# A change to a kernel

A Trainium2 kernel in raw Bass. Each change is traced through the code before it is run; then its result is given, and at the end why.

## The inputs

From the reference program:

~~~python
kernel_name = 'mk_audio_tower_d2_tok_audfeat768_r4_f1310f'
~~~

The reference program's inputs, by name, type and shape:

~~~text
x: float32 [16, 512, 192]
L0_tok_w_qkv: float32 [576, 192]
L0_tok_b_qkv: float32 [576]
L0_tok_w_proj: float32 [192, 192]
L0_tok_b_proj: float32 [192]
L0_attn_qkv_w: float32 [576, 192]
L0_attn_qkv_b: float32 [576]
L0_attn_qkv_B: float32 [576, 192]
L0_attn_proj_w: float32 [192, 192]
L0_attn_proj_b: float32 [192]
L0_attn_proj_B: float32 [192, 192]
L0_ffn_ln1_g: float32 [192]
L0_ffn_ln1_b: float32 [192]
L0_ffn_qkv_w: float32 [192, 576]
L0_ffn_proj_w: float32 [192, 192]
L0_ffn_proj_b: float32 [192]
L0_ffn_ln2_g: float32 [192]
L0_ffn_ln2_b: float32 [192]
L0_ffn_gate_w: float32 [192, 8]
L0_ffn_gate_b: float32 [8]
L0_ffn_w1: float32 [8, 192, 768]
L0_ffn_b1: float32 [8, 768]
L0_ffn_w2: float32 [8, 768, 192]
L0_ffn_b2: float32 [8, 192]
L1_attn_w_qkv: float32 [576, 192]
L1_attn_w_proj: float32 [192, 192]
L1_attn_b_proj: float32 [192]
L1_ffn_w1: float32 [768, 192]
L1_ffn_b1: float32 [768]
L1_ffn_w2: float32 [192, 768]
L1_ffn_b2: float32 [192]
~~~

## The kernel

This version passes the check below. Parts that the changes do not touch are left out, as marked.

~~~python
from contextlib import ExitStack
import numpy as np
import concourse.bass as bass
from concourse import mybir
from concourse.alu_op_type import AluOpType as ALU
ACT = mybir.ActivationFunctionType
F32 = mybir.dt.float32
BF16 = mybir.dt.bfloat16
I32 = mybir.dt.int32
U32 = mybir.dt.uint32
X = mybir.AxisListType.X
P = 128
B = 16
N_IN = 512
C = 192
HEADS = 12
HD = C // HEADS
STRIDE = 4
# ... lines 19 to 21 left out
GROUPS = 3
# ... lines 23 to 26 left out
TG = 512
# ... lines 28 to 30 left out
OT_REG = 0.1
SINKHORN_ITERS = 10
DIAG_VAL = 1000.0
Q_EPS = 1e-8
# ... lines 35 to 58 left out
OFFSET = {}
# ... lines 60 to 64 left out
def build(nc, x, packed, w1, w2, out):
    with ExitStack() as ctx:
# ... lines 67 to 69 left out
        def shared(name):
            part, _, stage = name.partition("_")
# ... lines 72 to 76 left out
        def after(name, n):
            return sem(name), n + B * shared(name)[1]
        def sem(name):
            name = shared(name)[0]
            if name not in sems:
                sems[name] = ctx.enter_context(nc.semaphore(name))
            return sems[name]
        ps = [ctx.enter_context(nc.psum_tensor(f"ps{s}", [P, 4, 512], F32)) for s in range(STREAMS)]
        consts = sb("consts", [P, PACKED])
        def const(name):
            at, rows, cols = OFFSET[name]
# ... lines 88 to 91 left out
        identb = sb("identb", [P, P], BF16)
        diag_off = sb("diag_off", [P, GROUPS, P], BF16)
        diag_one = sb("diag_one", [P, P])
# ... lines 95 to 118 left out
        neg_reg = sb("neg_reg", [P, 1])
# ... lines 120 to 127 left out
        bufs = []
# ... lines 129 to 178 left out
        def dve_stats(dve, part, s, n, keep):
            b = bufs[s]
            nc.vector.bn_stats(b.stats[:, 0:6], b.t1).then_inc(sem(f"{part}_stats"), 1)
            nc.vector.tensor_copy(keep, b.t1).then_inc(sem(f"{part}_kept"), 1)
            dve.wait_ge(*after(f"{part}_stats", n))
            nc.vector.tensor_scalar(allstats[:, bass.ds(n - 1, 1), :].rearrange("p o c -> p (o c)"),
                                    b.stats[:, 0:6], 1.0, None, ALU.mult).then_inc(sem(f"{part}_mv"), 1)
        def rsqrt_steps(y, v, t):
            yield lambda: nc.vector.tensor_scalar(y.bitcast(I32), v.bitcast(I32), -0.5, 1597463007.0,
                                                  ALU.mult, ALU.add)
            for _ in range(3):
                yield lambda: nc.vector.tensor_tensor(t, y, y, ALU.mult)
                yield lambda: nc.vector.scalar_tensor_tensor(out=t, in0=t, scalar=-0.5, in1=v, op0=ALU.mult,
                                                             op1=ALU.mult)
                yield lambda: nc.vector.scalar_tensor_tensor(out=y, in0=t, scalar=1.5, in1=y, op0=ALU.add,
                                                             op1=ALU.mult)
        def dve_normalize(dve, pre, s, n, src, dst):
            nc.vector.tensor_scalar(dst, src, meanvar[:, bass.ds(n - 1, 1), 0:1].rearrange("p o c -> p (o c)"),
                                    rstd[:, bass.ds(n - 1, 1)], ALU.subtract, ALU.mult).then_inc(
                                        sem(f"{pre}_xn"), 1)
        def pe_turn(pe, wait, done, s, n, src, bank):
            pe.wait_ge(*after(wait, n))
            for c in range(2):
                last = nc.tensor.transpose(ps[s][0:HC, bank, c * P:(c + 1) * P],
                                           src[:, c * HC:(c + 1) * HC], ident[:, :])
            last.then_inc(sem(done), 1)
        def act_turned(act, wait, done, s, n, dst, bank, gain=None, bias=None):
            act.wait_ge(*after(wait, n))
            if gain is None:
                nc.scalar.activation(dst, ps[s][0:HC, bank, 0:2 * P].rearrange("p (c n) -> p c n", c=2),
                                     ACT.Copy).then_inc(sem(done), 1)
                return
            for c in range(2):
                last = nc.scalar.activation(dst[:, c, :], ps[s][0:HC, bank, c * P:(c + 1) * P], ACT.Identity,
                                            bias=bias[:, c:c + 1], scale=gain[:, c:c + 1])
            last.then_inc(sem(done), 1)
        def at_pe_qkv(pe, pre, s, n, w):
            pe.wait_ge(*after(f"{pre}_xT", n))
            xT = bufs[s].xT
            for c in range(2):
                nc.tensor.matmul(ps[s][:, 0, 0:2 * C], xT[:, c, 0:P], w[:, c, 0:2 * C],
                                 start=(c == 0), stop=(c == 1))
            for c in range(2):
                last = nc.tensor.matmul(ps[s][:, 1, 0:C], xT[:, c, 0:P], w[:, c, 2 * C:3 * C],
                                        start=(c == 0), stop=(c == 1))
            last.then_inc(sem(f"{pre}_qkv"), 1)
        def dve_split_v(dve, pre, s, n):
            b = bufs[s]
            nc.vector.tensor_copy(b.v_hi, b.v_ext[:, 0:HEADS, :]).then_inc(sem(f"{pre}_vhi"), 1)
            dve.wait_ge(*after(f"{pre}_vhi", n))
            nc.vector.tensor_tensor(b.v_lo, b.v_ext[:, 0:HEADS, :], b.v_hi, ALU.subtract)
        def at_dve_qkv(dve, pre, s, n, bias):
            b = bufs[s]
            dve.wait_ge(*after(f"{pre}_qkv", n))
            qk = ps[s][:, 0, 0:2 * C].rearrange("p (h d) -> p h d", d=HD)
            v = ps[s][:, 1, 0:C].rearrange("p (h d) -> p h d", d=HD)
            if bias is None:
                nc.vector.tensor_copy(b.qk_pad[:, 0:2 * HEADS, 0:HD], qk)
                last = nc.vector.tensor_copy(b.v_ext[:, 0:HEADS, 0:HD], v)
            else:
                bv = bias.rearrange("p (h d) -> p h d", d=HD)
                nc.vector.tensor_tensor(b.qk_pad[:, 0:2 * HEADS, 0:HD], qk, bv[:, 0:2 * HEADS, :], ALU.add)
                last = nc.vector.tensor_tensor(b.v_ext[:, 0:HEADS, 0:HD], v, bv[:, 2 * HEADS:, :], ALU.add)
# ... lines 242 to 244 left out
        def at_pe_turn_qk(pe, pre, s, n):
            pe.wait_ge(*after(f"{pre}_pad", n))
            b = bufs[s]
            for g in range(2 * GROUPS):
# ... lines 249 to 251 left out
        def at_act_qk(act, pre, s, n):
            b = bufs[s]
            act.wait_ge(*after(f"{pre}_qkturned", n))
            flat = ps[s][:, 0:2, :].rearrange("p b n -> p (b n)")
            nc.scalar.activation(b.kT[:, :, 0, :], flat[:, GROUPS * P:2 * GROUPS * P].rearrange(
                "p (g n) -> p g n", g=GROUPS), ACT.Copy)
            nc.scalar.activation(b.qT, flat[:, 0:GROUPS * P].rearrange("p (g n) -> p g n", g=GROUPS),
# ... lines 259 to 264 stand in the diff
        def score_view(s):
            return ps[s][:, :, 0:GROUPS * P].rearrange("p j (g k) -> p j g k", g=GROUPS)
        def at_pe_scores(pe, pre, s, n):
            b = bufs[s]
            pe.wait_ge(*after(f"{pre}_qkT", n))
            for h in HEAD_ORDER:
                g, r = h // 4, 32 * (h % 4)
                last = nc.tensor.matmul(ps[s][:, h % 4, g * P:(g + 1) * P], b.qT[r:r + HD, g, :],
                                        b.kT[r:r + HD, g, 0, :], start=True, stop=True)
            last.then_inc(sem(f"{pre}_scores"), 1)
        def dve_softmax_shift(dve, wait, pre, s, n, sc, a, g, keys):
            b = bufs[s]
            dve.wait_ge(*after(wait, n))
            for k in range(a):
                last = nc.vector.tensor_reduce(b.mx[:, k * g:(k + 1) * g], sc[:, k], X, ALU.max)
# ... lines 280 to 282 left out
            for k in range(a):
                last = nc.vector.tensor_tensor(p4[:, k], sc[:, k],
                                               b.mx[:, k * g:(k + 1) * g].unsqueeze(2).to_broadcast([P, g, keys]),
                                               ALU.subtract)
            last.then_inc(sem(f"{pre}_shifted"), 1)
        def act_exp(act, pre, s, n):
            act.wait_ge(*after(f"{pre}_shifted", n))
            nc.scalar.activation(bufs[s].p, bufs[s].p, ACT.Exp, scale=SCALE).then_inc(sem(f"{pre}_probs"), 1)
# ... lines 291 to 296 left out
        def act_probs(act, pre, s, n):
            act.wait_ge(*after(f"{pre}_pturned", n))
            nc.scalar.activation(bufs[s].pT[:, 0:8 * P],
                                 ps[s][:, 0:2, :].rearrange("p b n -> p (b n)"),
                                 ACT.Copy).then_inc(sem(f"{pre}_pT_a"), 1)
        def dve_probs(dve, pre, s, n):
            dve.wait_ge(*after(f"{pre}_pturned", n))
            nc.vector.tensor_copy(bufs[s].pT[:, 8 * P:12 * P], ps[s][:, 2, :]).then_inc(sem(f"{pre}_pT_b"), 1)
# ... lines 305 to 308 left out
        def at_dve_probs(dve, pre, s, n):
            dve.wait_ge(*after(f"{pre}_pT_hi", n))
            nc.vector.tensor_tensor(bufs[s].pT_lo, ps[s][:, 0:3, :].rearrange("p b n -> p (b n)"),
                                    bufs[s].pT_hi, ALU.subtract).then_inc(sem(f"{pre}_pT_lo"), 1)
# ... lines 313 to 323 left out
        def dve_softmax_norm(dve, pre, s, n, at=0):
# ... lines 325 to 327 left out
            nc.vector.reciprocal(b.rec[:, :], o[:, :, HD]).then_inc(sem(f"{pre}_rec"), 1)
# ... lines 329 to 332 left out
        def pe_project(pe, pre, s, n, w):
            pe.wait_ge(*after(f"{pre}_onT", n))
            for c in range(2):
                last = nc.tensor.matmul(ps[s][:, 1, 0:C], bufs[s].onT[:, c, :], w[:, c, :],
                                        start=(c == 0), stop=(c == 1))
            last.then_inc(sem(f"{pre}_proj"), 1)
# ... lines 339 to 354 left out
        def _(sp):
            sp.dma_start(consts[:, :], packed[:, :]).then_inc(sem("consts_loaded"), 16)
            for s in range(STREAMS):
                sp.dma_start(bufs[s].xT, x[s]).then_inc(sem(f"tok_x{s}"), 16)
# ... lines 359 to 398 left out
        def _(pool):
            nc.gpsimd.memset(ident[:, :], 0.0).then_inc(sem("mask_zero"), 1)
            nc.gpsimd.memset(identb[:, :], 0.0).then_inc(sem("mask_zero"), 1)
            nc.gpsimd.memset(diag_off[:, :, :], 0.0).then_inc(sem("mask_zero"), 1)
            nc.gpsimd.memset(diag_one[:, :], 0.0).then_inc(sem("mask_zero"), 1)
# ... lines 404 to 436 left out
        def _(pe):
# ... lines 438 to 442 left out
            def tok_qk(s, n, dma):
                pe.wait_ge(sem(f"tok_x{s}"), dma)
                xT = bufs[s].xT
                for part in range(2):
                    o = tiles(s, 2 * part, STRIDE)
                    for t in range(STRIDE):
                        for c in range(2):
                            cols = slice(t, N_IN, STRIDE) if part == 0 else slice(t * P, (t + 1) * P)
# ... lines 451 to 453 left out
                    last.then_inc(sem(f"tok_{'qk'[part]}"), 1)
# ... lines 455 to 473 left out
            def tok_scores(s, n, half):
# ... lines 475 to 489 left out
                last.then_inc(sem(f"tok{half}_scores"), 1)
            def tok_pv(s, n, half):
                b = bufs[s]
                pe.wait_ge(*after(f"tok{half}_pT_a", n))
                pe.wait_ge(*after(f"tok{half}_pT_b", n))
                pT = b.pT.rearrange("p (l h n) -> p l h n", l=6, h=2)
# ... lines 496 to 504 left out
                last.then_inc(sem(f"tok{half}_pv" if half == 0 else "tok_pv"), 1)
            with pe.Fori(0, B - STREAMS + 1, STREAMS) as i:
# ... lines 507 to 515 left out
                both(lambda s, n: pe_project(pe, "tok", s, n, tok_pw), i + 1)
                pe.wait_ge(sem("tok_h"), i + STREAMS)
            for pre, w, pw in (("at", chunks("at_w"), chunks("at_pw")), ("ff", chunks("ff_w"), chunks("ff_pw"))):
                with pe.Fori(0, B - STREAMS + 1, STREAMS) as i:
                    both(lambda s, n: pe_turn(pe, f"{pre}_xn", f"{pre}_xturned", s, n, bufs[s].xn, 0), i + 1)
# ... lines 521 to 525 left out
                    both(lambda s, n: pe_turn(pe, f"{pre}_on", f"{pre}_oturned", s, n, bufs[s].on, 0), i + 1)
                    both(lambda s, n: pe_project(pe, pre, s, n, pw), i + 1)
            with pe.Fori(0, B - STREAMS + 1, STREAMS) as i:
                both(lambda s, n: pe_turn(pe, "ff2_xn", "ff2_xturned", s, n, bufs[s].xn, 0), i + 1)
                def gate(s, n):
                    pe.wait_ge(*after("ff2_xT", n))
                    for c in range(2):
                        last = nc.tensor.matmul(ps[s][:, 1, 0:EXPERTS], bufs[s].xT[:, c, 0:P],
# ... lines 534 to 537 left out
            with pe.Fori(0, B - STREAMS + 1, STREAMS) as i:
# ... lines 539 to 542 left out
                def bias2(s, n):
                    pe.wait_ge(*after("moe_cwT", n))
                    nc.tensor.matmul(ps[s][:, 1, 0:C], bufs[s].onT[0:EXPERTS, 0, :], const("b2"),
# ... lines 546 to 549 left out
            with pe.Fori(0, EXPERTS - 1, 2) as e:
                for k in range(2):
                    pe.wait_ge(sem(f"moe_w1_{k}"), e * 8 + 16)
                    pe.wait_ge(sem(f"moe_w2_{k}"), e * 8 + 16)
                    for g in range(NG):
                        moe_up(pe, e, k, g)
                        if g > 0:
# ... lines 557 to 588 stand in the diff
                if it == 0:
                    pe.wait_ge(*after("l1_kernel_lo", n))
                else:
                    pe.wait_ge(sem("l1_xlo"), halfs(n, it - 1))
                for k in range(HEADS):
                    for part in (b.hi, b.lo):
                        last = nc.tensor.matmul(ps[s][:, 3, SUMS + 2 * k:SUMS + 2 * k + 2],
                                                part[:, k * P:(k + 1) * P], b.x_parts[:, k, :],
                                                start=(part is b.hi), stop=(part is b.lo))
                last.then_inc(sem("l1_sums"), 1)
            def l1_turn_u(s, n):
# ... lines 600 to 608 stand in the diff
            def l1_turn_max(s, n):
                pe.wait_ge(*after("l1_rowmax", n))
                nc.tensor.transpose(ps[s][0:HEADS, 3, 0:P], bufs[s].stats12, ident[:, :]).then_inc(
                    sem("l1_maxturned"), 1)
            def l1_spread_max(s, n):
# ... lines 614 to 660 stand in the diff
            p0 = ps[0]
            pe.wait_ge(sem("q_wmax"), 1)
            for c in range(2):
                last = nc.tensor.transpose(p0[0:HC, 3, c * P:(c + 1) * P], wmax[:, c * HC:(c + 1) * HC], ident[:, :])
            last.then_inc(sem("q_wmaxturned"), 1)
# ... lines 666 to 678 left out
            for c in range(2):
                for m in range(HT):
                    nc.tensor.transpose(tb[0:HC, c, m * P:(m + 1) * P], w1_q[:, m, c * HC:(c + 1) * HC],
                                        identb[:, :])
            for c in range(2):
                for m in range(HT):
                    last = nc.tensor.transpose(tb[:, 2 + m // 3, (m % 3) * C + c * HC:(m % 3) * C + (c + 1) * HC],
                                               w2_q[:, c, m * P:(m + 1) * P], identb[0:HC, 0:HC])
# ... lines 687 to 726 left out
        def _(act):
# ... lines 728 to 739 left out
            for pre in ("at", "ff"):
                with act.Fori(0, B - STREAMS + 1, STREAMS) as i:
                    gain, bias = (const("ln1_g"), const("ln1_b")) if pre == "ff" else (None, None)
                    both(lambda s, n: act_turned(act, f"{pre}_xturned", f"{pre}_xT", s, n,
                                                 bufs[s].xT[:, :, 0:P], 0, gain, bias), i + 1)
# ... lines 745 to 747 left out
                    both(lambda s, n: act_turned(act, f"{pre}_oturned", f"{pre}_onT", s, n, bufs[s].onT, 0), i + 1)
            with act.Fori(0, B - STREAMS + 1, STREAMS) as i:
                both(lambda s, n: act_turned(act, "ff2_xturned", "ff2_xT", s, n, bufs[s].xT[:, :, 0:P], 0,
                                             const("ln2_g"), const("ln2_b")), i + 1)
                def keep(s, n):
                    act.wait_ge(*after("ff2_xT", n))
                    for c in range(2):
                        last = nc.scalar.activation(featT[:, c, bass.ds((i + s) * P, P)],
                                                    bufs[s].xT[:, c, 0:P], ACT.Copy)
# ... lines 757 to 760 left out
            nc.scalar.activation(gw[:, :, 1:2], gw[:, :, 3:4], ACT.Exp).then_inc(sem("moe_gapexp"), 1)
            with act.Fori(0, B - STREAMS + 1, STREAMS) as i:
                def cwT(s, n):
                    act.wait_ge(*after("moe_cwturned", n))
                    nc.scalar.activation(bufs[s].onT[0:EXPERTS, 0, :], ps[s][0:EXPERTS, 0, 0:P],
# ... lines 766 to 768 left out
            with act.Fori(0, EXPERTS - 1, 2) as e:
                for k in range(2):
# ... lines 771 to 773 left out
                    for g in range(NG):
                        act.wait_ge(sem("moe_out"), e * B + k * B + g * 4 + 4)
                        for m in range(HT):
                            act.wait_ge(sem("moe_hidden"), e * (NG * HT) + k * NG * HT + g * HT + m + 1)
                            nc.scalar.activation(he[g % 2][:, m, :], ps[0][:, (g * HT + m) % 4, :], ACT.Gelu,
                                                 bias=b1cur[:, k, m:m + 1]).then_inc(
# ... lines 780 to 795 stand in the diff
                                     ACT.Copy).then_inc(sem("l1_uT"), 1)
            def probs(s, n):
                act.wait_ge(*after("l1_z", n))
                nc.scalar.activation(bufs[s].hi, bufs[s].pT, ACT.Exp).then_inc(sem("l1_probs_hi"), 1)
                act.wait_ge(*after("l1_probs_hi", n))
                nc.scalar.activation(bufs[s].pT, bufs[s].pT, ACT.Exp).then_inc(sem("l1_probs"), 1)
# ... lines 802 to 815 stand in the diff
                    act.wait_ge(*after("q_xturned", n))
                    for c in range(2):
                        last = nc.scalar.activation(featT[:, c, bass.ds((i + s) * P, P)],
                                                    ps[s][0:HC, 0, c * P:(c + 1) * P], ACT.Copy)
# ... lines 820 to 822 left out
            for g in range(NG):
                for m in range(HT):
                    k = g * HT + m
                    act.wait_ge(sem("q_up"), k + 1)
                    nc.scalar.activation(gelu_out[:, m, g * TG:(g + 1) * TG], ps[k % 8 // 4][:, k % 4, :],
                                         ACT.Gelu, bias=const("q_b1")[:, m:m + 1],
                                         scale=small[:, 48 + m:49 + m]).then_inc(sem("q_gelu"), 1)
        @block.vector
        def _(dve):
            for s in range(STREAMS):
                nc.vector.memset(bufs[s].qk_pad, 0.0).then_inc(sem("pads_ready"), 1)
                nc.vector.memset(bufs[s].v_ext, 1.0).then_inc(sem("pads_ready"), 1)
            nc.vector.memset(neg_reg[:, :], -1.0 / OT_REG).then_inc(sem("pads_ready"), 1)
# ... lines 836 to 843 left out
            def residual(pre, s, n, h, bias):
                dve.wait_ge(*after(f"{pre}_proj", n))
                nc.vector.tensor_tensor(bufs[s].t1, ps[s][:, 1, 0:C], bias, ALU.add).then_inc(sem(f"{pre}_biased"), 1)
                dve.wait_ge(*after(f"{pre}_biased", n))
                nc.vector.tensor_tensor(bufs[s].t1, h, bufs[s].t1, ALU.add).then_inc(sem(f"{pre}_h"), 1)
            tok_b = const("tok_b")
            def tok_pool(s, n):
                dve.wait_ge(*after("tok_q", n))
                q4 = ps[s][:, 0:2, :].rearrange("p b n -> p (b n)").rearrange("p (t n) -> p n t", t=STRIDE)
                nc.vector.tensor_reduce(bufs[s].xn, q4[:, 0:C, :], X, ALU.max).then_inc(sem("tok_pooled"), 1)
# ... lines 854 to 875 left out
            def tok_qT(s, n):
                dve.wait_ge(*after("tok_turned", n))
                nc.vector.tensor_copy(bufs[s].qT, ps[s][:, 3, 0:GROUPS * P].rearrange(
                    "p (g n) -> p g n", g=GROUPS)).then_inc(sem("tok_qT"), 1)
            with dve.Fori(0, B - STREAMS + 1, STREAMS) as i:
# ... lines 881 to 890 left out
                def tok_out(s, n):
                    dve.wait_ge(*after("tok_proj", n))
                    nc.vector.tensor_tensor(bufs[s].t1, ps[s][:, 1, 0:C], const("tok_pb"), ALU.add).then_inc(sem("tok_h"), 1)
# ... lines 894 to 896 left out
            def rstd_all(part):
                dve.wait_ge(*after(f"{part}_mv", B))
# ... lines 899 to 917 left out
            with dve.Fori(0, B - STREAMS + 1, STREAMS) as i:
                def own_residual(s, n):
                    nc.vector.tensor_scalar(bufs[s].t1, row(n),
                                            meanvar[:, bass.ds(n - 1, 1), 0:1].rearrange("p o c -> p (o c)"),
                                            rstd[:, bass.ds(n - 1, 1)], ALU.subtract, ALU.mult).then_inc(
# ... lines 923 to 927 left out
            with dve.Fori(0, B - STREAMS + 1, STREAMS) as i:
# ... lines 929 to 933 left out
                def ff_out(s, n):
# ... lines 935 to 937 left out
                    nc.vector.tensor_tensor(row(n), row(n), bufs[s].t1, ALU.add).then_inc(sem("ff_sum"), 1)
                both(ff_out, i + 1)
            rstd_all("n3")
            with dve.Fori(0, B - STREAMS + 1, STREAMS) as i:
                both(lambda s, n: dve_normalize(dve, "ff2", s, n, row(n, x3), bufs[s].xn), i + 1)
                def take_logits(s, n):
                    dve.wait_ge(*after("ff_logits", n))
                    nc.vector.tensor_tensor(logits[:, bass.ds(i + s, 1), :].rearrange("p o c -> p (o c)"),
                                            ps[s][:, 1, 0:EXPERTS], const("gate_b"), ALU.add).then_inc(
# ... lines 947 to 965 left out
            link(nc.vector.tensor_tensor(logits[:, :, :], ia, gidx[:, :, 1:2].to_broadcast([P, B, EXPERTS]),
                                         ALU.is_equal))
            link(nc.vector.tensor_tensor(cw[:, :, :], cw[:, :, :], gw[:, :, 2:3].to_broadcast([P, B, EXPERTS]),
                                         ALU.mult))
            link(nc.vector.tensor_tensor(logits[:, :, :], logits[:, :, :],
                                         gw[:, :, 1:2].to_broadcast([P, B, EXPERTS]), ALU.mult))
            nc.vector.tensor_tensor(cw[:, :, :], cw[:, :, :], logits[:, :, :], ALU.add).then_inc(sem("moe_cw"), 1)
            dve.wait_ge(sem("moe_cw"), 1)
            with dve.Fori(0, B - STREAMS + 1, STREAMS) as i:
# ... lines 975 to 979 left out
                def add_bias2(s, n):
                    dve.wait_ge(*after("moe_bias2", n))
                    nc.vector.tensor_tensor(row(n), row(n), ps[s][:, 1, 0:C], ALU.add).then_inc(
# ... lines 983 to 989 left out
            with dve.Fori(0, EXPERTS - 1, 2) as e:
                for k in range(2):
                    nc.vector.tensor_copy(cwcur[:, k, :].unsqueeze(2), cw[:, :, bass.ds(e + k, 1)]).then_inc(
                        sem("moe_cwcur"), 1)
                    dve.wait_ge(sem("moe_cwcur"), e + k + 1)
                    for t in range(B):
                        dve.wait_ge(sem("moe_out"), e * B + k * B + t + 1 + 8)
                        nc.vector.scalar_tensor_tensor(
                            out=hs[:, t, :], in0=ps[1][:, t % 4, 0:C], scalar=cwcur[:, k, t:t + 1],
                            in1=hs[:, t, :], op0=ALU.mult, op1=ALU.add).then_inc(sem("moe_added"), 1)
            dve.wait_ge(sem("moe_added"), EXPERTS * B + 4)
            nc.vector.memset(bufs[0].qk_pad, 0.0)
            nc.vector.memset(bufs[0].v_ext[:, 0:HEADS, :], 1.0)
            for t in range(B):
                nc.vector.bn_stats(allstats[:, t, :], hs[:, t, :]).then_inc(sem("n4_mv"), 1)
            rstd_all("n4")
# ... lines 1006 to 1014 stand in the diff
                                        ALU.add).then_inc(sem("l1_norm2"), 1)
# ... lines 1016 to 1048 stand in the diff
                dve.wait_ge(sem("l1_sums"), half_steps(n, it))
                nc.vector.tensor_reduce(b.n2, ps[s][:, 3, SUMS:SUMS + 2 * HEADS].rearrange(
                    "p (h k) -> p h k", k=2), X, ALU.add).then_inc(sem("l1_summed"), 1)
                dve.wait_ge(sem("l1_summed"), half_steps(n, it))
                if it < 2 * SINKHORN_ITERS - 1:
                    with nc.allow_low_precision(reason="the second part holds what this one leaves"):
                        nc.vector.reciprocal(b.x_parts[:, :, 0], b.n2)
                nc.vector.reciprocal(x, b.n2).then_inc(sem("l1_scaled"), 1)
                dve.wait_ge(sem("l1_scaled"), half_steps(n, it))
                if it < 2 * SINKHORN_ITERS - 1:
                    nc.vector.tensor_tensor(b.x_parts[:, :, 1], x, b.x_parts[:, :, 0],
                                            ALU.subtract).then_inc(sem("l1_xlo"), 1)
            def split_u(s, n):
                b = bufs[s]
                nc.vector.tensor_copy(b.u_parts[:, 0:HEADS], b.rec).then_inc(sem("l1_u0"), 1)
                dve.wait_ge(*after("l1_u0", n))
                nc.vector.tensor_tensor(b.nt, b.rec, b.u_parts[:, 0:HEADS], ALU.subtract).then_inc(
                    sem("l1_ur"), 1)
                dve.wait_ge(*after("l1_ur", n))
                nc.vector.tensor_copy(b.u_parts[:, HEADS:2 * HEADS], b.nt).then_inc(sem("l1_u1"), 1)
# ... lines 1069 to 1084 stand in the diff
                nc.vector.tensor_reduce(b.stats[0:HEADS, 0:1], ps[s][0:HEADS, 3, 0:P], X,
                                        ALU.max).then_inc(sem("l1_headmax"), 1)
                dve.wait_ge(*after("l1_headmax", n))
                nc.vector.reciprocal(b.stats[0:HEADS, 1:2], b.stats[0:HEADS, 0:1]).then_inc(
                    sem("l1_headrec"), 1)
# ... lines 1090 to 1108 stand in the diff
                dve_stats(dve, "n5", s, n, row(n))
            def l1_stage(post, half, pre):
                for it in range(2 * SINKHORN_ITERS):
                    if half:
                        rescale(*half, it)
# ... lines 1114 to 1145 stand in the diff
                both(lambda s, n: dve_normalize(dve, "q", s, n, row(n), bufs[s].xn), i + 1)
                dve.wait_ge(sem("q_featT"), i + STREAMS)
            dve.wait_ge(sem("q_featT"), B)
            A96 = slice(0, HC)
            hi2, lo2, abs2 = small[A96, 0:2], small[A96, 2:4], small[A96, 4:6]
# ... lines 1151 to 1154 left out
            def absmax(dst, src):
                return nc.vector.tensor_reduce(dst, src, X, ALU.max, apply_absolute_value=True)
            nc.vector.tensor_reduce(wmax, w1n.rearrange("p m n -> p n m"), X, ALU.max,
                                    apply_absolute_value=True).then_inc(sem("q_wmax"), 1)
            nc.vector.tensor_reduce(hi2, featT[:, :, :], X, ALU.max)
            link(nc.vector.tensor_reduce(lo2, featT[:, :, :], X, ALU.min))
# ... lines 1161 to 1163 left out
            link(nc.vector.tensor_reduce(wm2, ps[0][A96, 3, 0:2 * P].rearrange("p (c n) -> p c n", c=2), X, ALU.max))
            link(nc.vector.reciprocal(wm2, wm2))
            link(nc.vector.tensor_tensor(wm2, abs2, wm2, ALU.mult))
            for step in rsqrt_steps(abs2, wm2, pw2):
                link(step())
# ... lines 1169 to 1172 left out
            link(nc.vector.tensor_scalar(up2, up2, 1.0, None, ALU.add))
# ... lines 1174 to 1177 left out
            link(nc.vector.reciprocal(rc2, cs2))
# ... lines 1179 to 1183 left out
            def quant_range(pre, rows, at):
# ... lines 1185 to 1191 left out
                sc, lo, hi, rs = (small[:, at + k:at + k + 1] for k in (4, 5, 6, 10))
# ... lines 1193 to 1238 left out
            nc.vector.tensor_reduce(small[:, 30:31], small[:, 64:64 + NG], X, ALU.max).then_inc(sem("q_hmax"), 1)
            dve.wait_ge(sem("q_hmaxturned"), 1)
            nc.vector.tensor_reduce(small[0:1, 31:32], ps[0][0:1, 0, 0:P], X, ALU.max).then_inc(sem("q_hmaxone"), 1)
# ... lines 1242 to 1247 left out
            for g in range(NG):
                part = gelu_out[:, :, g * TG:(g + 1) * TG]
                link(nc.vector.tensor_scalar(part, part, rsh, ROUND, ALU.mult, ALU.add))
                nc.vector.tensor_scalar(hqs[g], part, ROUND, 127.0, ALU.subtract, ALU.min).then_inc(sem("q_hq"), 1)
# ... lines 1252 to 1265 left out
            nc.vector.tensor_tensor(hs[:, :, :], hs[:, :, :], oq, ALU.add).then_inc(sem("result"), 1)
# ... lines 1267 to 1291 left out
    for name, (at, n, cols) in OFFSET.items():
# ... lines 1293 to 1304 left out
~~~

## The check

Each version is built for the chip and then run in the instruction-level simulator with its race detector on. The run must end, and the outputs must be finite and agree with the reference within bounds. A version can fail by a data race, a semaphore race, a deadlock, NaN or inf, wrong values, a read of memory that it has not written, or a refusal by the build. The simulator fills memory that was never written with NaN and refuses most reads of bytes that still belong to an earlier tile.

## Change 1, to the kernel above

~~~diff
--- before.py
+++ after.py
@@ -259,6 +259,7 @@
                                  ACT.Copy).then_inc(sem(f"{pre}_qkT"), 1)
         HEAD_ORDER = [g * 4 + j for g in range(GROUPS) for j in range(4)]
         SUMS = 400
+        BANK_ORDER = (0, 2, 3, 1)
         TOK_PV = 300
         def place(h):
             return (h % 4) * GROUPS + h // 4
@@ -557,32 +558,30 @@
                             moe_down(pe, e, k, g - 1)
                     moe_down(pe, e, k, NG - 1)
             l1_w, l1_pw = chunks("l1_w"), chunks("l1_pw")
-            def l1_qv(s, n):
-                pe.wait_ge(*after("l1_xT", n))
-                for part in range(2):
-                    for c in range(2):
-                        last = nc.tensor.matmul(ps[s][:, 2, part * C:(part + 1) * C], bufs[s].xT[:, c, 0:P],
-                                                l1_w[:, c, 2 * part * C:(2 * part + 1) * C],
-                                                start=(c == 0), stop=(c == 1))
-                last.then_inc(sem("l1_qv"), 1)
+            def l1_qv(s, n, part, c):
+                if part == 0 and c == 0:
+                    pe.wait_ge(*after("l1_xT", n))
+                last = nc.tensor.matmul(ps[s][:, 2 - part, part * C:(part + 1) * C], bufs[s].xT[:, c, 0:P],
+                                        l1_w[:, c, 2 * part * C:(2 * part + 1) * C],
+                                        start=(c == 0), stop=(c == 1))
+                if c == 1:
+                    last.then_inc(sem("l1_" + "qv"[part]), 1)
             def l1_turn_q(s, n):
                 pe.wait_ge(*after("l1_pad", n))
                 for g in range(GROUPS):
-                    last = nc.tensor.transpose(ps[s][:, 3, g * P:(g + 1) * P],
+                    last = nc.tensor.transpose(ps[s][:, 0, g * P:(g + 1) * P],
                                                bufs[s].qk_pad[:, 4 * g:4 * g + 4, :], ident[:, :])
                 last.then_inc(sem("l1_qturned"), 1)
-            def l1_gram(s, n, j):
-                b = bufs[s]
-                if j == 0:
-                    pe.wait_ge(*after("l1_qT", n))
-                nc.tensor.matmul(ps[s][:, j, 0:GROUPS * P], identb[:, :],
-                                 diag_off[:, :, :].rearrange("p a n -> p (a n)"),
-                                 start=True, stop=False, skip_group_check=True)
-                for g in range(GROUPS):
-                    last = nc.tensor.matmul(ps[s][:, j, g * P:(g + 1) * P], b.qT[32 * j:32 * j + HD, g, :],
-                                            b.qT[32 * j:32 * j + HD, g, :], start=False, stop=True,
-                                            skip_group_check=True)
-                if j == 3:
+            def l1_gram(s, n, j, g):
+                b = bufs[s]
+                if g == 0:
+                    nc.tensor.matmul(ps[s][:, j, 0:GROUPS * P], identb[:, :],
+                                     diag_off[:, :, :].rearrange("p a n -> p (a n)"),
+                                     start=True, stop=False, skip_group_check=True)
+                last = nc.tensor.matmul(ps[s][:, j, g * P:(g + 1) * P], b.qT[32 * j:32 * j + HD, g, :],
+                                        b.qT[32 * j:32 * j + HD, g, :], start=False, stop=True,
+                                        skip_group_check=True)
+                if g == GROUPS - 1:
                     last.then_inc(sem("l1_gram"), 1)
             def l1_half_step(s, n, it):
                 b = bufs[s]
@@ -600,9 +599,10 @@
                 pe.wait_ge(*after("l1_uparts", n))
                 nc.tensor.transpose(ps[s][:, 3, 0:P // 2].bitcast(BF16), bufs[s].u_parts,
                                     identb[:, :]).then_inc(sem("l1_uturned"), 1)
-            def l1_u_rows(s, n):
-                pe.wait_ge(*after("l1_uT", n))
-                for h in range(HEADS):
+            def l1_u_rows(s, n, half):
+                if half == 0:
+                    pe.wait_ge(*after("l1_uT", n))
+                for h in range(8 * half, 8 + 4 * half):
                     last = nc.tensor.matmul(ps[s][:, h // 4, (h % 4) * P:(h % 4 + 1) * P],
                                             pick[:, h, :], bufs[s].uT_parts, start=True, stop=True)
                 last.then_inc(sem("l1_urows"), 1)
@@ -614,47 +614,82 @@
                 pe.wait_ge(*after("l1_maxdiag", n))
                 nc.tensor.matmul(ps[s][:, 3, P:P + HEADS], ones[0:HEADS, :], bufs[s].maxdiag,
                                  start=True, stop=True).then_inc(sem("l1_maxspread"), 1)
-            def l1_pv(s, n):
-                b = bufs[s]
-                pe.wait_ge(*after("l1_probs_lo", n))
+            def l1_pv_diagonal(s, n):
+                nc.tensor.matmul(ps[s][:, 3, 0:HEADS * (HD + 1)], diag_one[:, :], bufs[s].v_ext[:, 0:HEADS, :],
+                                 start=True, stop=False, skip_group_check=True)
+            def l1_pv(s, n, half):
+                b = bufs[s]
                 o = ps[s][:, 3, 0:HEADS * (HD + 1)]
-                nc.tensor.matmul(o, diag_one[:, :], b.v_ext[:, 0:HEADS, :], start=True, stop=False,
-                                 skip_group_check=True)
-                for h in range(HEADS):
+                if half == 0:
+                    pe.wait_ge(*after("l1_probs_lo", n))
+                for h in range(HEADS // 2 * half, HEADS // 2 * (half + 1)):
                     for part in (b.hi, b.lo):
                         for v in (b.v_hi, b.v_lo):
                             last = nc.tensor.matmul(o[:, h * (HD + 1):(h + 1) * (HD + 1)],
                                                     part[:, place(h) * P:(place(h) + 1) * P], v[:, h, :],
                                                     start=False, stop=True, skip_group_check=True)
-                last.then_inc(sem("l1_pv"), 1)
+                if half == 1:
+                    last.then_inc(sem("l1_pv"), 1)
+            def l1_project(s, n, c):
+                if c == 0:
+                    pe.wait_ge(*after("l1_onT", n))
+                last = nc.tensor.matmul(ps[s][:, 1, 0:C], bufs[s].onT[:, c, :], l1_pw[:, c, :],
+                                        start=(c == 0), stop=(c == 1))
+                if c == 1:
+                    last.then_inc(sem("l1_proj"), 1)
             def l1_stage(post, half, pre):
                 for it in range(2 * SINKHORN_ITERS):
                     if half:
                         l1_half_step(*half, it)
+                    if pre and it == 14:
+                        pe.wait_ge(*after("l1_vcopy", pre[1]))
                     if post:
                         if it == 1:
                             l1_turn_u(*post)
-                        if it == 2:
-                            l1_u_rows(*post)
+                        if it in (2, 3):
+                            l1_u_rows(*post, it - 2)
+                        if it == 6:
+                            l1_turn_max(*post)
+                        if it == 7:
+                            l1_spread_max(*post)
+                        if it == 9:
+                            l1_pv_diagonal(*post)
+                        if it in (11, 12):
+                            l1_pv(*post, it - 11)
+                        if it == 13:
+                            pe_turn(pe, "l1_on", "l1_oturned", *post, bufs[post[0]].on, 3)
+                        if it in (14, 15):
+                            l1_project(*post, it - 14)
+                    if pre:
                         if it == 4:
-                            l1_turn_max(*post)
-                        if it == 5:
-                            l1_spread_max(*post)
-                        if it == 8:
-                            l1_pv(*post)
-                        if it == 9:
-                            pe_turn(pe, "l1_on", "l1_oturned", *post, bufs[post[0]].on, 0)
-                        if it == 10:
-                            pe_project(pe, "l1", *post, l1_pw)
-                    if pre:
-                        if it == 5:
                             pe_turn(pe, "l1_xn", "l1_xturned", *pre, bufs[pre[0]].xn, 2)
-                        if it == 6:
-                            l1_qv(*pre)
-                        if it == 12:
+                        if it in (5, 6):
+                            l1_qv(*pre, 0, it - 5)
+                        if it in (8, 10):
+                            l1_qv(*pre, 1, (it - 8) // 2)
+                        if it == 13:
                             l1_turn_q(*pre)
-                        if it in (13, 14, 15, 16):
-                            l1_gram(*pre, it - 13)
+                        if it == 14:
+                            pe.wait_ge(*after("l1_qT", pre[1]))
+                            l1_gram(*pre, 0, 0)
+                            l1_gram(*pre, 0, 1)
+                        if it == 15:
+                            l1_gram(*pre, 0, 2)
+                            l1_gram(*pre, 2, 0)
+                        if it == 16:
+                            l1_gram(*pre, 2, 1)
+                            l1_gram(*pre, 2, 2)
+                        if it == 17:
+                            l1_gram(*pre, 3, 0)
+                            l1_gram(*pre, 3, 1)
+                        if it == 18:
+                            l1_gram(*pre, 3, 2)
+                            if post:
+                                pe.wait_ge(*after("l1_biased", post[1]))
+                            l1_gram(*pre, 1, 0)
+                        if it == 19:
+                            l1_gram(*pre, 1, 1)
+                            l1_gram(*pre, 1, 2)
             sinkhorn_stages(pe, l1_stage)
             with pe.Fori(0, B - STREAMS + 1, STREAMS) as i:
                 both(lambda s, n: pe_turn(pe, "q_xn", "q_xturned", s, n, bufs[s].xn, 0), i + 1)
@@ -780,16 +815,17 @@
                                                      sem("moe_gelu"), 1)
             def qT(s, n):
                 act.wait_ge(*after("l1_qturned", n))
-                nc.scalar.activation(bufs[s].qT, ps[s][:, 3, 0:GROUPS * P].rearrange(
+                nc.scalar.activation(bufs[s].qT, ps[s][:, 0, 0:GROUPS * P].rearrange(
                     "p (g n) -> p g n", g=GROUPS), ACT.Copy).then_inc(sem("l1_qT"), 1)
-            def kernel_exp(s, n):
-                act.wait_ge(*after("l1_gram", n))
-                nc.scalar.activation(bufs[s].hi.rearrange("p (j n) -> p j n", j=4),
-                                     ps[s][:, :, 0:GROUPS * P], ACT.Exp,
-                                     scale=1.0 / OT_REG, bias=neg_reg[:, 0:1])
-                nc.scalar.activation(bufs[s].p.rearrange("p (j n) -> p j n", j=4),
-                                     ps[s][:, :, 0:GROUPS * P], ACT.Exp,
-                                     scale=1.0 / OT_REG, bias=neg_reg[:, 0:1]).then_inc(sem("l1_kernel"), 1)
+            def kernel_exp(s, n, k):
+                b = bufs[s]
+                j = BANK_ORDER[k]
+                act.wait_ge(sem("l1_gram"), n * 4 + (k + 1 - 4))
+                for dst in (b.hi, b.p):
+                    last = nc.scalar.activation(dst[:, j * GROUPS * P:(j + 1) * GROUPS * P],
+                                                ps[s][:, j, 0:GROUPS * P], ACT.Exp,
+                                                scale=1.0 / OT_REG, bias=neg_reg[:, 0:1])
+                last.then_inc(sem("l1_kernel"), 1)
             def uT(s, n):
                 act.wait_ge(*after("l1_uturned", n))
                 nc.scalar.activation(bufs[s].uT_parts, ps[s][0:3 * HEADS, 3, 0:P // 2].bitcast(BF16),
@@ -802,14 +838,15 @@
             def l1_stage(post, half, pre):
                 if post:
                     uT(*post)
-                    probs(*post)
                 if pre:
                     act_turned(act, "l1_xturned", "l1_xT", *pre, bufs[pre[0]].xT[:, :, 0:P], 2)
                 if post:
+                    probs(*post)
                     act_turned(act, "l1_oturned", "l1_onT", *post, bufs[post[0]].onT, 0)
                 if pre:
                     qT(*pre)
-                    kernel_exp(*pre)
+                    for k in range(4):
+                        kernel_exp(*pre, k)
             sinkhorn_stages(act, l1_stage)
             with act.Fori(0, B - STREAMS + 1, STREAMS) as i:
                 def keep(s, n):
@@ -1006,9 +1043,9 @@
             def q_squares(s, n):
                 b = bufs[s]
                 q, q2 = b.p[:, 0:C], b.p[:, C:2 * C]
-                dve.wait_ge(*after("l1_qv", n))
-                nc.vector.tensor_copy(q, ps[s][:, 2, 0:C]).then_inc(sem("l1_q"), 1)
                 dve.wait_ge(*after("l1_q", n))
+                nc.vector.tensor_copy(q, ps[s][:, 2, 0:C]).then_inc(sem("l1_qcopy"), 1)
+                dve.wait_ge(*after("l1_qcopy", n))
                 nc.vector.tensor_tensor(q2, q, q, ALU.mult).then_inc(sem("l1_squares"), 1)
                 dve.wait_ge(*after("l1_squares", n))
                 nc.vector.tensor_reduce(b.n2, q2.rearrange("p (h d) -> p h d", d=HD), X,
@@ -1016,33 +1053,39 @@
                 dve.wait_ge(*after("l1_norm2", n))
             def q_newton(s, n, lo, hi):
                 b = bufs[s]
-                for k, step in enumerate(rsqrt_steps(b.sv, b.n2, b.nt)):
+                for k, step in enumerate(rsqrt_steps(b.stats12, b.n2, b.nt)):
                     if lo <= k < hi:
                         step().then_inc(sem("l1_newton"), 1)
                         dve.wait_ge(sem("l1_newton"), n * 10 + (k + 1 - 10))
-            def q_lengths(s, n):
-                b = bufs[s]
-                nc.vector.tensor_tensor(b.sv, b.sv, b.n2, ALU.mult).then_inc(sem("l1_root"), 1)
+            def q_unit(s, n):
+                b = bufs[s]
+                length = b.stats12
+                nc.vector.tensor_tensor(length, length, b.n2, ALU.mult).then_inc(sem("l1_root"), 1)
                 dve.wait_ge(*after("l1_root", n))
-                nc.vector.tensor_scalar(b.sv, b.sv, Q_EPS, None, ALU.add).then_inc(sem("l1_norm"), 1)
+                nc.vector.tensor_scalar(length, length, Q_EPS, None, ALU.add).then_inc(sem("l1_norm"), 1)
                 dve.wait_ge(*after("l1_norm", n))
-                nc.vector.reciprocal(b.sv, b.sv).then_inc(sem("l1_rnorm"), 1)
-            def q_unit(s, n):
-                b = bufs[s]
+                nc.vector.reciprocal(length, length).then_inc(sem("l1_rnorm"), 1)
                 dve.wait_ge(*after("l1_rnorm", n))
                 nc.vector.tensor_tensor(b.qk_pad[:, 0:HEADS, 0:HD], b.p[:, 0:C].rearrange("p (h d) -> p h d", d=HD),
-                                        b.sv.unsqueeze(2).to_broadcast([P, HEADS, HD]), ALU.mult)
+                                        length.unsqueeze(2).to_broadcast([P, HEADS, HD]),
+                                        ALU.mult).then_inc(sem("l1_pad"), 1)
                 nc.vector.memset(b.x_parts[:, :, 0:1], 1.0)
                 nc.vector.memset(b.x_parts[:, :, 1:2], 0.0)
-                nc.vector.tensor_copy(b.v_ext[:, 0:HEADS, 0:HD],
-                                      ps[s][:, 2, C:2 * C].rearrange("p (h d) -> p h d", d=HD)).then_inc(
-                                          sem("l1_pad"), 1)
-                dve.wait_ge(*after("l1_pad", n))
+            def take_v(s, n):
+                dve.wait_ge(*after("l1_v", n))
+                nc.vector.tensor_copy(bufs[s].v_ext[:, 0:HEADS, 0:HD],
+                                      ps[s][:, 1, C:2 * C].rearrange("p (h d) -> p h d", d=HD)).then_inc(
+                                          sem("l1_vcopy"), 1)
+                dve.wait_ge(*after("l1_vcopy", n))
                 dve_split_v(dve, "l1", s, n)
-            def kernel_lo(s, n):
-                b = bufs[s]
-                dve.wait_ge(*after("l1_kernel", n))
-                nc.vector.tensor_tensor(b.lo, b.p, b.hi, ALU.subtract).then_inc(sem("l1_kernel_lo"), 1)
+            def kernel_lo(s, n, k):
+                b = bufs[s]
+                cols = slice(BANK_ORDER[k] * GROUPS * P, (BANK_ORDER[k] + 1) * GROUPS * P)
+                dve.wait_ge(sem("l1_kernel"), n * 4 + (k + 1 - 4))
+                last = nc.vector.tensor_tensor(b.lo[:, cols], b.p[:, cols], b.hi[:, cols], ALU.subtract)
+                if k == 3:
+                    last.then_inc(sem("l1_kernel_lo"), 1)
+            HALF = HEADS // 2 * P
             def rescale(s, n, it):
                 b = bufs[s]
                 x = b.rec if it % 2 == 0 else b.mx
@@ -1069,16 +1112,22 @@
                 dve.wait_ge(*after("l1_u1", n))
                 nc.vector.tensor_tensor(b.u_parts[:, 2 * HEADS:3 * HEADS], b.nt, b.u_parts[:, HEADS:2 * HEADS],
                                         ALU.subtract).then_inc(sem("l1_uparts"), 1)
-            def transport(s, n):
-                b = bufs[s]
-                dve.wait_ge(*after("l1_urows", n))
-                nc.vector.tensor_tensor(b.pT, b.p, ps[s][:, 0:3, :].rearrange("p b n -> p (b n)"),
+            def transport(s, n, half):
+                b = bufs[s]
+                cols = slice(8 * P * half, (8 + 4 * half) * P)
+                dve.wait_ge(*after("l1_urows", 2 * n + (half - 1)))
+                nc.vector.tensor_tensor(b.pT[:, cols], b.p[:, cols],
+                                        ps[s][:, 0:3, :].rearrange("p b n -> p (b n)")[:, cols],
                                         ALU.mult).then_inc(sem("l1_ku"), 1)
-                dve.wait_ge(*after("l1_ku", n))
-                nc.vector.tensor_reduce(b.stats12, b.pT.rearrange("p (h n) -> p h n", h=HEADS), X,
-                                        ALU.max).then_inc(sem("l1_kumax"), 1)
-                dve.wait_ge(*after("l1_kumax", n))
-                nc.vector.tensor_tensor(b.stats12, b.stats12, b.mx, ALU.mult).then_inc(sem("l1_rowmax"), 1)
+            def row_max(s, n, half):
+                b = bufs[s]
+                dve.wait_ge(*after("l1_ku", 2 * n + (half - 1)))
+                nc.vector.tensor_reduce(b.stats12[:, 6 * half:6 * half + 6],
+                                        b.pT[:, half * HALF:(half + 1) * HALF].rearrange("p (h n) -> p h n", n=P),
+                                        X, ALU.max).then_inc(sem("l1_kumax"), 1)
+                if half == 1:
+                    dve.wait_ge(*after("l1_kumax", 2 * n))
+                    nc.vector.tensor_tensor(b.stats12, b.stats12, b.mx, ALU.mult).then_inc(sem("l1_rowmax"), 1)
             def head_max(s, n):
                 b = bufs[s]
                 dve.wait_ge(*after("l1_maxturned", n))
@@ -1090,19 +1139,26 @@
                 dve.wait_ge(*after("l1_headrec", n))
                 nc.vector.tensor_scalar(b.maxdiag, ident[0:HEADS, 0:HEADS], b.stats[0:HEADS, 1:2], SCALE,
                                         ALU.mult, ALU.mult).then_inc(sem("l1_maxdiag"), 1)
-            def scaled_z(s, n):
-                b = bufs[s]
+            def z_rows(s, n):
                 dve.wait_ge(*after("l1_maxspread", n))
-                nc.vector.tensor_tensor(b.sv, b.mx, ps[s][:, 3, P:P + HEADS], ALU.mult).then_inc(
+                nc.vector.tensor_tensor(bufs[s].sv, bufs[s].mx, ps[s][:, 3, P:P + HEADS], ALU.mult).then_inc(
                     sem("l1_sv"), 1)
                 dve.wait_ge(*after("l1_sv", n))
-                pT3 = b.pT.rearrange("p (h n) -> p h n", h=HEADS)
-                nc.vector.tensor_tensor(pT3, pT3, b.sv.unsqueeze(2).to_broadcast([P, HEADS, P]),
-                                        ALU.mult).then_inc(sem("l1_z"), 1)
-            def probs_lo(s, n):
-                b = bufs[s]
-                dve.wait_ge(*after("l1_probs", n))
-                nc.vector.tensor_tensor(b.lo, b.pT, b.hi, ALU.subtract).then_inc(sem("l1_probs_lo"), 1)
+            def scaled_z(s, n, half):
+                b = bufs[s]
+                z = b.pT[:, half * HALF:(half + 1) * HALF].rearrange("p (h n) -> p h n", n=P)
+                last = nc.vector.tensor_tensor(
+                    z, z, b.sv[:, 6 * half:6 * half + 6].unsqueeze(2).to_broadcast([P, 6, P]), ALU.mult)
+                if half == 1:
+                    last.then_inc(sem("l1_z"), 1)
+            def probs_lo(s, n, half):
+                b = bufs[s]
+                cols = slice(half * HALF, (half + 1) * HALF)
+                if half == 0:
+                    dve.wait_ge(*after("l1_probs", n))
+                last = nc.vector.tensor_tensor(b.lo[:, cols], b.pT[:, cols], b.hi[:, cols], ALU.subtract)
+                if half == 1:
+                    last.then_inc(sem("l1_probs_lo"), 1)
             def l1_out(s, n):
                 residual("l1", s, n, row(n), const("l1_pb"))
                 dve.wait_ge(*after("l1_h", n))
@@ -1114,32 +1170,44 @@
                     if post:
                         if it == 0:
                             split_u(*post)
-                        if it == 2:
-                            transport(*post)
-                        if it == 4:
+                        if it in (2, 3):
+                            transport(*post, it - 2)
+                        if it in (4, 5):
+                            row_max(*post, it - 4)
+                        if it == 6:
                             head_max(*post)
-                        if it == 5:
-                            scaled_z(*post)
                         if it == 7:
-                            probs_lo(*post)
-                        if it == 8:
+                            z_rows(*post)
+                        if it in (7, 8):
+                            scaled_z(*post, it - 7)
+                        if it in (10, 11):
+                            probs_lo(*post, it - 10)
+                        if it == 12:
                             dve_softmax_norm(dve, "l1", *post)
-                        if it == 10:
+                        if it == 15:
                             l1_out(*post)
                     if pre:
                         if it == 3:
                             dve_normalize(dve, "l1", *pre, row(pre[1]), bufs[pre[0]].xn)
                         if it == 6:
                             q_squares(*pre)
-                        if it in (7, 8, 9):
-                            q_newton(*pre, 3 * it - 21, 3 * it - 18)
-                        if it == 10:
-                            q_newton(*pre, 9, 10)
-                            q_lengths(*pre)
-                        if it == 11:
+                        if it in (7, 8):
+                            q_newton(*pre, it - 7, it - 6)
+                        if it == 9:
+                            q_newton(*pre, 2, 6)
+                        if it in (10, 11):
+                            q_newton(*pre, 2 * it - 14, 2 * it - 12)
+                        if it == 12:
                             q_unit(*pre)
+                        if it == 13:
+                            take_v(*pre)
+                        if it == 17:
+                            kernel_lo(*pre, 0)
                         if it == 18:
-                            kernel_lo(*pre)
+                            kernel_lo(*pre, 1)
+                        if it == 19:
+                            kernel_lo(*pre, 2)
+                            kernel_lo(*pre, 3)
             sinkhorn_stages(dve, l1_stage)
             rstd_all("n5")
             with dve.Fori(0, B - STREAMS + 1, STREAMS) as i:
~~~

### Trace

1. The hunks, in order.
- `BANK_ORDER = (0, 2, 3, 1)` is new.
- PE `l1_qv` is split by `part, c`. q goes to bank 2, v goes to bank 1 columns C:2C, with semaphores `l1_q` and `l1_v`.
- `l1_turn_q` moves from bank 3 to bank 0.
- `l1_gram` is split by head group, without its wait on `l1_qT`.
- `l1_u_rows` comes in halves (heads 0-7, then 8-11), with `l1_urows` incremented twice per n.
- `l1_pv_diagonal` is separated from `l1_pv`. The latter is halved, and `l1_project` is new.
- The PE schedule is rewritten. `pe_turn` of `on` now takes bank 3.
- ACT: `qT` reads bank 0, `kernel_exp` works per bank, and `act_turned` of x moves before `probs`.
- DVE: `l1_q` becomes `l1_qcopy`, lengths move from `sv` to `stats12`, `take_v` is new, and `transport`, `row_max`, `scaled_z`, `probs_lo` and `kernel_lo` are split.

2. q and v. `last.then_inc(sem("l1_" + "qv"[part]), 1)` fires at c == 1, once per part. `q_squares` waits on `l1_q`, and its own copy now increments `l1_qcopy`, so no name has two producers. `take_v` waits on `l1_v` and reads `ps[s][:, 1, C:2 * C]`, the columns that part 1 writes.

3. Could v's write to bank 1 (it 8) meet `transport` reading bank 1? Transport half 0 reads banks 0-1. PE at it 6 runs `l1_turn_max`, which waits on `l1_rowmax`, and that follows both `l1_ku` increments. Closed by that wait.

4. Could the x transpose into bank 2 (it 4) meet transport half 1, which reads bank 2? PE waits for `l1_xn`, which DVE raises at it 3 after `transport(*post, 1)`, later on the same queue. The Trainium skill's PSUM page says VectorE's queue is strict FIFO and an engine-attached update fires on instruction completion. No conflict here.

5. Counts. Gram per bank: `n * 4 + (k + 1 - 4)` gives 1, 2, 3, 4 for n = 1 and 61..64 for n = 16. PE finishes banks in the order 0, 2, 3, 1, which equals `BANK_ORDER`. `l1_kernel` counts the same way. `2 * n + (half - 1)` gives 1, 2 for n = 1 and 31, 32 for n = 16, matching two increments each of `l1_urows` and `l1_ku`. The `l1_kumax` wait is 2n, also right. The values agree.

6. Scratch reuse. `stats12` now holds the q lengths from it 7. Its earlier reader is the PE transpose of it 6, and `head_max` on DVE waits `l1_maxturned` before that. `b.p[:, 0:C]` is read by `q_unit` and overwritten by `kernel_exp` only after pad, turned q, qT and gram. `v_ext` is rewritten by `take_v` at it 13, after `dve_softmax_norm` at it 12 has consumed the attention output. That function's wait line is left out, but its input is the `l1_pv` result. Nothing printed breaks here.

7. The turned output. PE at it 13: `pe_turn(pe, "l1_on", "l1_oturned", *post, bufs[post[0]].on, 3)` writes `ps[s][0:HC, 3, 0:256]`. Which bank does ACT read? The unchanged line is `act_turned(act, "l1_oturned", "l1_onT", *post, bufs[post[0]].onT, 0)`, and `act_turned` reads `ps[s][0:HC, bank, 0:2 * P]` with bank = 0. Producer and consumer name different banks. `onT` therefore receives whatever bank 0 holds.

8. What holds bank 0 then? For `post`, the last writer is `l1_u_rows` half 0 (h 0-3), covering columns 0:512 on all 128 partitions. Those are finite scalings of u, not attention output. Two transposed chunks of `on` are replaced by u rows, and `l1_project` multiplies them by the weights. The values would be wrong for every n.

9. Is the wrong read also unordered with a write? In the same it 13, PE runs `l1_turn_q(*pre)`, which writes `ps[s][:, 0, g * P:(g + 1) * P]`, that is bank 0 columns 0:384. Its only wait is `l1_pad`, raised by DVE in `q_unit` at it 12. DVE does not wait for ACT's `onT` before it. PE waits for `l1_onT` only in `l1_project` at it 14, after `l1_turn_q`.

10. Do post and pre share a stream? The body of `sinkhorn_stages` is left out. The printed code guards pre's `l1_gram(*pre, 1, 0)` with post's `l1_biased`, and pre's `l1_vcopy` stands ahead of post's project. Those guards only make sense if post and pre use the same `ps[s]`, with `half` on the other stream.

11. So in a stage having both, `l1_oturned` releases ACT to read bank 0 while PE, next in its queue, transposes q into bank 0. The half step at it 14 is later still. The ACT read and the PE write touch the same bytes, same bank and same quadrants, with no semaphore between them. The Trainium skill's PSUM page counts ScalarE reading against TensorE writing one bank and quadrant as a collision, with colliding reads returning wrong data.

12. Would the old banks have hidden this? Formerly the turned output was in bank 0 and turned q in bank 3, so the ACT read matched and turned q went elsewhere. Moving q to bank 0 and `on` to bank 3 needed the ACT argument to move too, and only `qT` did.

13. `l1_pv_diagonal` at it 9 has no wait of its own. It writes bank 3 columns 0:204 with start. DVE `z_rows` reads bank 3 columns 128:140 at it 7. With `half` present, `l1_half_step` at it 9 waits `l1_xlo` of it 8, which DVE raises after `z_rows`, so that orders it. In a stage with `post` and neither `half` nor `pre`, nothing lies between `l1_spread_max` and the diagonal, since the `l1_probs_lo` wait now comes two trips later. The `if half:` tests hint at such a drain stage, but the stage list is not printed. It would be a second unordered pair.

14. Hang check. ACT order is uT, xT (PE it 4), probs (`l1_z` it 8), onT (it 13), qT (it 13), then gram. PE and DVE produce these in the same sequence, and PE's `l1_vcopy` wait at it 14 follows DVE it 13. `l1_out` at it 15 precedes PE's `l1_biased` wait at it 18. No cycle appears.

15. Weighing. The bank mismatch is certain, because PE writes bank 3 and ACT reads bank 0. Its value damage shows only when outputs are compared. Before that, the first stage with both post and pre has ACT's bank 0 read beside PE's bank 0 transposes, which the race detector should flag during the run. A possible bank 3 pair in the drain comes later. The forecast is a data race first, with wrong values as the alternative if the detector misses the pair.

Verdict before the run: it fails with a data race (chance of passing: 3 in 100).

### Result

The version failed with a data race.

~~~text
PsumBankConflict: PSUM bank conflict (core 0): PE WRITE(ps0) and the earlier Activation READ(ps0) both use PSUM bank 0, partitions 0-31, and nothing orders them: the earlier instruction is Activation instruction #610 and engine PE is only synchronized with Activation instructions through #609.
Prior Instruction I-4749 : ACT Activation wait:S[oturned]>=R[Activation_tmp_4746] out=[dt.float32@arena_set+9328:[[19968, 96], [1, 256]]] in=[dt.float32@ps0_set:[[2048, 96], [1, 256]], 0, 1, 0] func=ActivationFunctionType.Copy  update:S[onT]++1
Current Instruction I-2532 :  PE Matmult wait:S[l1_pad]>=R[PE_tmp_2529] out=[dt.float32@ps0_set:[[2048, 128], [1, 128]]] in=[dt.float32@ident_set:[[128, 128], [1, 128]], dt.float32@arena_set:[[19968, 128], [1, 128]]] start_tensor_calc=True stop_tensor_calc=True is_transpose=True tile_size=(128, 128) tile_position=(0, 0) 
~~~

## Trying a fix

Steps 7, 9 and 11 found this fault: Activation #610, which updates `onT`, reads `ps0` bank 0, while PE's transpose, waiting only on `l1_pad`, writes it; PE knows Activation through #609. The unchanged ACT argument must become 3. Step 13's unguarded diagonal likewise needs `l1_sv` before overwriting bank 3.

~~~diff
--- before.py
+++ after.py
@@ -616,4 +616,5 @@
                                  start=True, stop=True).then_inc(sem("l1_maxspread"), 1)
             def l1_pv_diagonal(s, n):
+                pe.wait_ge(*after("l1_sv", n))
                 nc.tensor.matmul(ps[s][:, 3, 0:HEADS * (HD + 1)], diag_one[:, :], bufs[s].v_ext[:, 0:HEADS, :],
                                  start=True, stop=False, skip_group_check=True)
@@ -843,5 +844,5 @@
                 if post:
                     probs(*post)
-                    act_turned(act, "l1_oturned", "l1_onT", *post, bufs[post[0]].onT, 0)
+                    act_turned(act, "l1_oturned", "l1_onT", *post, bufs[post[0]].onT, 3)
                 if pre:
                     qT(*pre)
~~~

ACT now reads the bank that `pe_turn` wrote, and bank 3 is next written by `l1_gram` after PE has waited for `l1_onT`. The new wait orders `z_rows` before the diagonal even without a half step. `l1_sv` rises once per n at trip 7, before PE's trip 9, so no cycle or count change appears. The remaining risk is a second fault in the left-out stage list or softmax lines. Chance of passing: 85 in 100.

The patched version passed the check.

The run confirms that both edits together remove the reported conflict and give passing outputs; the patched version was not run on a chip. Bank 3 as ACT's source cures the fault and gives up no part of the change. The `l1_sv` wait was not tested alone. Its need is likely only for a stage without `half`, which rests on the left-out stage list; with `half`, `l1_xlo` already gives that order.

## Why change 1 failed

The rule is in the message and on the PSUM page of the Trainium skill: a TensorE write and a ScalarE read of one bank and quadrant must be ordered. Before the change, turned q went to bank 3, and bank 0 was next written by `l1_gram`, after PE had waited for `l1_onT` in the projection. A chip would be harmed: `onT` would take bytes that are not the attention output whatever the timing, and an overlap can raise `PSUM_COLLISION`.

The trace in hindsight. The forecast of a data race was right, and steps 7, 9 and 11 decided it. Step 10 inferred from guards, with `sinkhorn_stages` left out, that post and pre share a stream; the message, with both accesses on `ps0`, supports that. The run of the failing version did not reach a verdict on step 13's pair, and the patched version closes it with `pe.wait_ge(*after("l1_sv", n))`, so the doubt stays likely but unproven. Step 14's claim of no cycle held in the patched version, which ran to the end.

To carry over. When a change moves a PSUM hand-off to another bank, check that the writer's and the reader's bank arguments both moved, and which semaphore orders the old bank's remaining reader against its new writer.
